# A change to a kernel

A Trainium2 kernel in raw Bass. Each change is traced through the code before it is run; then its result is given, and at the end why.

## The inputs

The reference program's inputs, by name, type and shape:

~~~text
x: float32 [64, 128, 256]
ctx_1024: float32 [64, 128, 256]
mask_BxS2_ik0: int32 [64, 128]
g_xattn: float32 [1]
g_ffn: float32 [1]
L0_xattn_Wq: float32 [256, 256]
L0_xattn_bq: float32 [256]
L0_xattn_Wk: float32 [256, 256]
L0_xattn_bk: float32 [256]
L0_xattn_Wv: float32 [256, 256]
L0_xattn_bv: float32 [256]
L0_ffn_Wg: float32 [8, 256]
L0_ffn_W1: float32 [8, 512, 256]
L0_ffn_W2: float32 [8, 256, 512]
L0_ffn_W3: float32 [8, 512, 256]
~~~

## The kernel

This version passes the check below. Parts that the changes do not touch are left out, as marked.

~~~python
from contextlib import ExitStack
import numpy as np
import concourse.bass as bass
from concourse import mybir
F32 = mybir.dt.float32
BF16 = mybir.dt.bfloat16
FP16 = mybir.dt.float16
F32R = mybir.dt.float32r
I32 = mybir.dt.int32
U32 = mybir.dt.uint32
ALU = mybir.AluOpType
ACT = mybir.ActivationFunctionType
AX_X = mybir.AxisListType.X
P = 128
D = 256
HEADS = 16
DH = 16
GB = 4
GT = GB * P
KD = D // P
VW = 32
# ... lines 22 to 24 left out
E = 8
F = 512
ROW = D + E
# ... lines 28 to 32 left out
A_K, B_K = SPLIT + 1, SPLIT + 3
# ... lines 34 to 36 left out
OT_AT = 2
R_AT, ST_AT = P, 2 * P
class Batch:
    def __init__(self, k, s, total):
        self.k, self.s, self.total = k + s // 8, s % 8, total
    def back(self, n):
        return Batch(self.k, self.s - n, self.total)
    @property
    def ok(self):
        return not isinstance(self.k, int) or 0 <= 8 * self.k + self.s < self.total
    def times(self, n, more=0):
        return self.k * (8 * n) + (self.s * n + more)
    def turn(self, ring, n, more=0):
        return self.k * (8 // ring * n) + (self.s // ring * n + more)
    @property
    def tok(self):
        return self.k * (8 * P) + self.s * P
    @property
    def j(self):
        return self.s % GB
    @property
    def group(self):
        return Group(self.k, self.s // GB, self.total // GB)
class Group:
    def __init__(self, k, p, total):
        self.k, self.p, self.total = k + p // 2, p % 2, total
    def on(self, n):
        return Group(self.k, self.p + n, self.total)
# ... lines 65 to 67 left out
    def times(self, n, more=0):
        return self.k * (2 * n) + (self.p * n + more)
    def turn(self, n, more=0):
# ... lines 71 to 77 left out
def wait(eng, sem, value):
    if not isinstance(value, int) or value > 0:
        eng.wait_ge(sem, value)
class Chain:
    def __init__(self, eng, sem, base=0, passed=None):
        self.eng, self.sem, self.base, self.n, self.passed = eng, sem, base, 0, passed
    def link(self, ins):
        ins.then_inc(self.sem, 1)
        self.n += 1
        self.eng.wait_ge(self.sem, self.base + self.n)
        if self.passed is not None and not isinstance(self.base, int):
            self.eng.sem_inc(self.passed, 1)
def attention(nc, ctx, w, x, ctx_t, mask, g_x, wq, bq, wk, bk, wv, bv, wg_t, out, rows, scores_t,
              mask_bias):
    n_tok = x.shape[0]
    NB = n_tok // P
    NG = NB // GB
# ... lines 95 to 98 left out
    def bank(name, dt=F32):
        return ctx.enter_context(nc.psum_tensor(name, [P, 512], dt))
    ident, passed = w["ident"], w["passed"]
# ... lines 102 to 107 left out
    mask_nat = sb("mask_nat", [NB, P], I32)
    bias_nat = sb("bias_nat", [NB, P], BF16)
    x_in = [sb(f"x_in{p}", [P, GB, D]) for p in range(2)]
    c_t = [sb(f"c_t{p}", [P, KD, GT]) for p in range(2)]
    mask_b = [sb(f"mask_b{p}", [P, GT], I32) for p in range(2)]
    stats1, mv1 = sb("stats1", [P, GB, 6]), sb("mv1", [P, GB, 2])
    v1, y1, t1, nm1 = sb("v1", [P, GB]), sb("y1", [P, GB]), sb("t1", [P, GB]), sb("nm1", [P, GB])
    xn, xn_t = sb("xn", [P, GB, D]), sb("xn_t", [P, KD, GT])
# ... lines 116 to 119 left out
    v_aug = [sb(f"v_aug{p}", [P, GB, HEADS, VW]) for p in range(2)]
# ... lines 121 to 125 left out
    x_res = [sb(f"x_res{p}", [P, GB, D]) for p in range(2)]
    x2 = [sb(f"x2_{p}", [P, GB, D]) for p in range(2)]
    stats2 = sb("stats2", [P, 6])
    mv2 = [sb(f"mv2_{p}", [P, GB, 2]) for p in range(2)]
    v2, y2, t2 = sb("v2", [P, GB]), sb("y2", [P, GB]), sb("t2", [P, GB])
    nm2 = sb("nm2", [P, GB])
    row = [sb(f"row{p}", [P, GB, ROW]) for p in range(2)]
    xn2_t = sb("xn2_t", [P, KD, GT])
    s_t = sb("s_t", [P, P])
    a_ps = [bank(f"a_ps{i}") for i in range(2)]
    b_ps = [bank(f"b_ps{i}") for i in range(2)]
    pv_ps = bank("pv_ps")
    f_ps = bank("f_ps")
    m_ps = bank("m_ps")
    o_ps = bank("o_ps")
    s_wq, s_wk, s_wv, s_misc = sem("s_wq"), sem("s_wk"), sem("s_wv"), sem("s_misc")
    s_ones, s_zero, s_rows1 = sem("s_ones"), sem("s_zero"), sem("s_rows1")
    s_bias, s_bias_st, s_gx = sem("s_bias"), sem("s_bias_st"), sem("s_gx")
    s_x = [sem(f"s_x{p}") for p in range(2)]
    s_c = [sem(f"s_c{p}") for p in range(2)]
    s_mv1, s_ln1, s_xn = sem("s_mv1"), sem("s_ln1"), sem("s_xn")
    s_st1 = sem("s_st1")
    f_done = sem("f_done")
    f_free = [sem(f"f_free{i}") for i in range(2)]
    q_hi, q_mid, q_lo = sem("q_hi"), sem("q_mid"), sem("q_lo")
    k_hi, k_r, k_mid, k_lo = sem("k_hi"), sem("k_r"), sem("k_mid"), sem("k_lo")
    s_q = [sem(f"s_q{p}") for p in range(2)]
    s_k = [sem(f"s_k{p}") for p in range(2)]
    a_done, max_done = sem("a_done"), sem("max_done")
    mt_done, nhi_done, nmid_done = sem("mt_done"), sem("nhi_done"), sem("nmid_done")
    s_m = [sem(f"s_m{i}") for i in range(2)]
    b_done, exp_done, pv_done, pv_out = sem("b_done"), sem("exp_done"), sem("pv_done"), sem("pv_out")
    ot_done, rd_done, ot_out, x2_done, st2_done, mv2_done, ln2 = (
        sem("ot_done"), sem("rd_done"), sem("ot_out"), sem("x2_done"), sem("st2_done"), sem("mv2_done"), sem("ln2"))
    xn2_done, xt2_done, xt2_out = sem("xn2_done"), sem("xt2_done"), sem("xt2_out")
    r_done, r_out, st_done, st_out = sem("r_done"), sem("r_out"), sem("st_done"), sem("st_out")
    s_res = [sem(f"s_res{p}") for p in range(2)]
    s_out = [sem(f"s_out{p}") for p in range(2)]
    s_row = [sem(f"s_row{p}") for p in range(2)]
    s_sc = sem("s_sc")
    def steps(eng, step):
        for g in range(4):
            for j in range(GB):
                step(eng, Batch(g // 2, 4 * (g % 2) + j, NB))
        with eng.Fori(2, NG // 2 - 1, 1) as k:
            for s in range(2 * GB):
                step(eng, Batch(k, s, NB))
        for g in range(NG - 2, NG + 4):
            for j in range(GB):
# ... lines 175 to 196 stand in the diff
            def load_const(dst, src, ready):
                sp.dma_start(dst, src).then_inc(ready, 16)
            def square(m):
                return m.rearrange("(k p) n -> p k n", p=P)
            def over_rows(v):
                return v.rearrange("(a n) -> a n", a=1).to_broadcast([P, v.shape[0]])
            def load_x(g):
                if g.ok:
                    wait(sp, s_xn, g.times(4, -4))
                    sp.sem_inc(passed, 1)
                    sp.dma_start(x_in[g.p][:], x[bass.ds(g.tok, GT), :].rearrange("(t p) d -> p t d", p=P)).then_inc(s_x[g.p], 16)
            def load_c(g):
                if g.ok:
                    wait(sp, f_done, g.times(8, -8))
                    sp.sem_inc(passed, 1)
                    wait(sp, f_free[1], g.times(4, -5))
                    sp.sem_inc(passed, 1)
                    sp.dma_start(c_t[g.p][:], ctx_t[:, bass.ds(g.tok, GT)].rearrange("(k p) t -> p k t", p=P)).then_inc(s_c[g.p], 16)
                    sp.dma_start(mask_b[g.p][:], mask.rearrange("b (a s) -> a (b s)", a=1)[:, bass.ds(g.tok, GT)].to_broadcast([P, GT])).then_inc(s_c[g.p], 16)
            def stacked(st, r):
                return st[r:SPLIT:len(Q_ROWS), :, :].rearrange("d (h k) t -> d h (k t)", k=KD)
            def flat(parts, part):
                return parts[:, part, :, :].rearrange("p k t -> p (k t)")
            def stack_q(g):
                if not g.ok:
                    return
                wait(sp, b_done, g.times(16, -16))
                for part, ready in ((HI, q_hi), (MID, q_mid), (LO, q_lo)):
                    sp.wait_ge(ready, g.times(2, 2))
                    for r, have in enumerate(Q_ROWS):
                        if have == part:
                            sp.dma_start(stacked(q_st[g.p], r), flat(q_part, part)).then_inc(s_q[g.p], 16)
            def stack_k(g):
                if not g.ok:
                    return
                wait(sp, b_done, g.times(16, -16))
                sp.sem_inc(passed, 1)
                sp.dma_start(k_st[g.p][MASK_ROW:MASK_ROW + 1, :, :],
                             mask_bias[0:1, bass.ds(g.tok, GT)].unsqueeze(1).to_broadcast([1, HEADS, GT])).then_inc(s_k[g.p], 16)
                for part, ready in ((HI, k_hi), (MID, k_mid), (LO, k_lo)):
                    sp.wait_ge(ready, g.times(2, 2))
                    for r, have in enumerate(K_ROWS):
                        if have == part:
                            sp.dma_start(stacked(k_st[g.p], r), flat(k_part, part)).then_inc(s_k[g.p], 16)
            def residual(g):
                if g.ok:
# ... lines 243 to 245 left out
            def max_rows(b):
                if b.ok:
                    sp.wait_ge(nmid_done, b.times(1, 1))
                    for i in range(2):
                        r = MAX_ROW + i
                        sp.dma_start(q_st[b.group.p][r:r + 1, :, b.j * P:(b.j + 1) * P], neg_m[b.s % 2][:, i, :]).then_inc(s_m[b.s % 2], 16)
            def store_x2(g):
                if g.ok:
                    sp.wait_ge(x2_done, g.times(4, 4))
                    sp.sem_inc(passed, 1)
                    sp.dma_start(out[bass.ds(g.tok, GT), :].rearrange("(t p) d -> p t d", p=P), x2[g.p][:]).then_inc(s_out[g.p], 16)
            def store_scores(g):
                if g.ok:
                    sp.wait_ge(r_out, g.times(1, 1))
                    sp.sem_inc(passed, 1)
                    sp.dma_start(scores_t[:, bass.ds(g.tile, P)], s_t[:]).then_inc(s_sc, 16)
            def store_rows(g):
                if g.ok:
                    sp.wait_ge(st_out, g.times(1, 1))
                    sp.sem_inc(passed, 1)
                    sp.dma_start(rows[bass.ds(g.tok, GT), :].rearrange("(t p) d -> p t d", p=P), row[g.p][:]).then_inc(s_row[g.p], 16)
            load_x(Group(0, 0, NG))
            load_const(wq_sb[:], square(wq), s_wq)
            load_const(bq_sb[:], bq, s_wq)
            load_c(Group(0, 0, NG))
            load_const(mask_nat[:], mask, s_misc)
            load_const(wk_sb[:], square(wk), s_wk)
            load_const(bk_sb[:], bk, s_wk)
            load_const(wv_sb[:], square(wv), s_wv)
            load_const(bv_sb[:], over_rows(bv), s_wv)
            load_x(Group(0, 1, NG))
            sp.wait_ge(s_ones, 1)
            for p in range(2):
                load_const(q_st[p][MASK_ROW:MASK_ROW + 1, :, :], ones_bf[:], s_rows1)
                for i in range(2):
                    load_const(k_st[p][MAX_ROW + i:MAX_ROW + i + 1, :, :], ones_bf[:], s_rows1)
            sp.wait_ge(s_bias, 1)
            sp.dma_start(mask_bias.rearrange("a (b s) -> (a b) s", s=P), bias_nat[:]).then_inc(s_bias_st, 16)
            sp.wait_ge(s_bias_st, 16)
            stack_q(Group(0, 0, NG))
            sp.wait_ge(s_zero, 3)
            load_const(wg_sb[:, :, 0:E], square(wg_t), s_misc)
            load_const(gx_raw[:], over_rows(g_x), s_misc)
            load_c(Group(0, 1, NG))
            stack_k(Group(0, 0, NG))
            def step(sp, b):
                g = b.group
                if b.j == 0:
                    residual(g)
                    load_x(g.on(2))
                    load_c(g.on(2))
# ... lines 297 to 305 stand in the diff
            steps(sp, step)
            for p in range(2):
                sp.wait_ge(s_out[p], 16 * (NG // 2))
                sp.wait_ge(s_row[p], 16 * (NG // 2))
            sp.wait_ge(s_sc, 16 * NG)
            sp.wait_ge(s_rows1, 16 * 6)
        @block.gpsimd
        def _(pool):
            for p in range(2):
                pool.memset(v_aug[p][:], 0.0).then_inc(s_zero, 1)
            pool.memset(wg_sb[:], 0.0).then_inc(s_zero, 1)
            pool.memset(ident[:], 0.0).then_inc(w["s_id"], 1)
            pool.wait_ge(w["s_id"], 1)
            pool.affine_select(out=ident[:], in_=ident[:], compare_op=ALU.not_equal, fill=1.0, base=0,
                               pattern=[[-1, P]], channel_multiplier=1).then_inc(w["s_id"], 1)
            def rsqrt(c, var, v, y, t):
                c.link(pool.tensor_scalar(v[:], var, EPS, None, ALU.add))
                c.link(pool.tensor_scalar(y[:].bitcast(I32), v[:].bitcast(I32), -0.5, MAGIC, ALU.mult, ALU.add))
                for _ in range(3):
                    c.link(pool.tensor_tensor(t[:], y[:], y[:], ALU.mult))
                    c.link(pool.tensor_tensor(t[:], t[:], v[:], ALU.mult))
                    c.link(pool.tensor_scalar(t[:], t[:], -0.5, 1.5, ALU.mult, ALU.add))
                    c.link(pool.tensor_tensor(y[:], y[:], t[:], ALU.mult))
            def scales(c, mv, v, y, t, nm):
                rsqrt(c, mv[:, :, 1], v, y, t)
                c.link(pool.tensor_tensor(t[:], mv[:, :, 0], y[:], ALU.mult))
                c.link(pool.tensor_scalar(nm[:], t[:], -1.0, None, ALU.mult))
                assert c.n == LN_OPS
            def ln1(g):
                if g.ok:
                    pool.wait_ge(s_mv1, g.times(4, 4))
                    wait(pool, s_xn, g.times(4))
                    pool.sem_inc(passed, 1)
                    scales(Chain(pool, s_ln1, g.times(LN_OPS), passed), mv1, v1, y1, t1, nm1)
            def ln2_scales(g):
                if g.ok:
                    pool.wait_ge(mv2_done, g.times(4, 4))
                    wait(pool, xn2_done, g.times(4))
                    pool.sem_inc(passed, 1)
                    scales(Chain(pool, ln2, g.times(LN_OPS), passed), mv2[g.p], v2, y2, t2, nm2)
            def split_q(g, m):
                if g.ok:
                    pool.wait_ge(q_mid, g.times(2, m + 1))
                    pool.tensor_tensor(q_part[:, LO, m, :], q_rest[:, m, :], q_part[:, MID, m, :], ALU.subtract).then_inc(q_lo, 1)
            def rest_k(g, m):
                if g.ok:
                    pool.wait_ge(k_hi, g.times(2, m + 1))
# ... lines 353 to 365 left out
            def step(pool, b):
                g = b.group
# ... lines 368 to 379 left out
        def _(act):
            def f_wait(g, u):
                act.wait_ge(f_done, g.times(8, u + 1))
            def xn_t_out(g, k):
                if g.ok:
                    f_wait(g, k)
                    act.activation(xn_t[:, k, :], f_bank(g, k)[:], ACT.Copy).then_inc(f_free[k], 1)
            def hi_q(g, m):
                if g.ok:
                    f_wait(g, 2 + m)
                    if m == 0:
                        last = g.on(-1)
                        wait(act, s_q[last.p], last.turn(Q_SENT, Q_SENT))
                    act.activation(q_part[:, HI, m, :], f_bank(g, m)[:], ACT.Identity, bias=bq_sb[:, m:m + 1]).then_inc(q_hi, 1)
            def mid_q(g, m):
                if g.ok:
                    act.wait_ge(f_free[m], g.times(4, 2))
                    act.activation(q_part[:, MID, m, :], q_rest[:, m, :], ACT.Copy).then_inc(q_mid, 1)
            def hi_k(g, m):
                if g.ok:
                    act.wait_ge(f_free[m], g.times(4, 3))
                    if m == 0:
                        last = g.on(-1)
                        wait(act, s_k[last.p], last.turn(K_SENT, K_SENT))
                    act.activation(k_part[:, HI, m, :], k_val[:, m, :], ACT.Copy).then_inc(k_hi, 1)
            def mid_k(g, m):
                if g.ok:
                    act.wait_ge(k_r, g.times(2, m + 1))
                    act.activation(k_part[:, MID, m, :], k_rest[:, m, :], ACT.Copy).then_inc(k_mid, 1)
            def normalise(g, ts):
                if g.ok:
                    act.wait_ge(s_ln1, g.times(LN_OPS, LN_OPS))
                    wait(act, f_done, g.times(8, -6))
                    act.wait_ge(s_x[g.p], g.turn(16, 16))
                    for t in ts:
                        act.activation(xn[:, t, :], x_in[g.p][:, t, :], ACT.Identity, bias=nm1[:, t:t + 1],
                                       scale=y1[:, t:t + 1]).then_inc(s_xn, 1)
            def exp(b, q):
                if b.ok:
                    act.wait_ge(b_done, b.times(4, q + 1))
                    if q == 0:
                        wait(act, pv_done, b.times(1, -1))
                    act.activation(p_t[b.s % 2][:, 4 * q:4 * q + 4, :], b_ps[q % 2][:].rearrange("p (h s) -> p h s", s=P),
                                   ACT.Exp, scale=SCALE).then_inc(exp_done, 1)
            def neg_hi(b):
                if b.ok:
                    act.wait_ge(mt_done, b.times(1, 1))
                    wait(act, s_m[b.s % 2], b.turn(2, 32))
                    act.activation(neg_m[b.s % 2][:, 0, :], m_ps[0:HEADS, 0:P], ACT.Copy, scale=-1.0).then_inc(nhi_done, 1)
            def pv_copy(b):
                if b.ok:
                    act.wait_ge(pv_done, b.times(1, 1))
                    wait(act, ot_done, b.times(1, -1))
                    act.activation(o_t[b.s % 2][:], pv_ps[:].rearrange("p (a s) -> p a s", s=P), ACT.Copy).then_inc(pv_out, 1)
            def normalise2(g, ts):
                if g.ok:
                    act.wait_ge(ln2, g.times(LN_OPS, LN_OPS))
                    wait(act, s_row[g.p], g.turn(16))
                    for t in ts:
                        act.activation(row[g.p][:, t, 0:D], x2[g.p][:, t, :], ACT.Identity, bias=nm2[:, t:t + 1],
                                       scale=y2[:, t:t + 1]).then_inc(xn2_done, 1)
            def xt2_copy(g, k):
# ... lines 442 to 448 stand in the diff
                    wait(act, s_sc, g.times(16))
                    wait(act, st_done, g.times(1))
                    act.activation(s_t[:], m_ps[:, R_AT:R_AT + P], ACT.Copy).then_inc(r_out, 1)
            act.wait_ge(s_wq, 32)
            g = Group(0, 0, NG)
            normalise(g, range(GB))
            for k in range(KD):
                xn_t_out(g, k)
            for m in range(KD):
                hi_q(g, m)
                mid_q(g, m)
            for m in range(KD):
                hi_k(g, m)
                mid_k(g, m)
            normalise(Group(0, 1, NG), range(GB))
            act.wait_ge(s_misc, 16 * 3)
            act.activation(gx[:], gx_raw[:], ACT.Tanh).then_inc(s_gx, 1)
            def step(act, b):
                g, f = b.group, b.group.on(1)
                exp(b.back(3), 3)
                if b.j == 0:
                    xn_t_out(f, 0)
                if b.j == 1:
                    hi_q(f, 0)
# ... lines 473 to 482 stand in the diff
                    normalise(g.on(2), (0, 1))
                exp(b.back(2), 0)
                exp(b.back(2), 1)
                if b.j == 1:
                    mid_q(f, 0)
                if b.j == 2:
                    mid_k(f, 0)
                if b.j == 0:
                    xn_t_out(f, 1)
                if b.j == 1:
# ... lines 493 to 505 stand in the diff
                if b.j == 2:
                    mid_k(f, 1)
            steps(act, step)
        @block.vector
        def _(dve):
            dve.memset(ones_bf[:], 1.0).then_inc(s_ones, 1)
            def stats(g, ts):
                if not g.ok:
                    return
                dve.wait_ge(s_x[g.p], g.turn(16, 16))
                wait(dve, s_ln1, g.times(LN_OPS))
                for t in ts:
                    dve.bn_stats(stats1[:, t, :], x_in[g.p][:, t, :]).then_inc(s_st1, 1)
                dve.wait_ge(s_st1, g.times(4, ts[-1] + 1))
                dve.sem_inc(passed, 1)
                for t in ts:
                    dve.bn_aggr(mv1[:, t, :], stats1[:, t, :]).then_inc(s_mv1, 1)
            def rest_q(g, m):
                if g.ok:
                    dve.wait_ge(q_hi, g.times(2, m + 1))
                    wait(dve, q_lo, g.times(2, m - 1))
                    dve.scalar_tensor_tensor(out=q_rest[:, m, :], in0=f_bank(g, m)[:], scalar=bq_sb[:, m:m + 1],
                                             in1=q_part[:, HI, m, :], op0=ALU.add, op1=ALU.subtract).then_inc(f_free[m], 1)
            def make_k(g, m):
                if g.ok:
                    dve.wait_ge(f_done, g.times(8, 5 + m))
                    dve.wait_ge(s_c[g.p], g.turn(32, 32))
                    wait(dve, k_r, g.times(2, m - 1))
                    dve.scalar_tensor_tensor(out=k_val[:, m, :], in0=f_bank(g, m)[:], scalar=bk_sb[:, m:m + 1],
                                             in1=mask_b[g.p][:], op0=ALU.add, op1=ALU.mult).then_inc(f_free[m], 1)
            def make_v(g, i):
                if g.ok:
                    dve.wait_ge(f_done, g.times(8, 7 + i))
                    if i == 0:
                        wait(dve, pv_done, g.times(4, -4))
                    for t in range(2):
                        ins = dve.tensor_tensor(v_aug[g.p][:, 2 * i + t, :, 0:DH],
                                                f_bank(g, i)[:, t * D:(t + 1) * D].rearrange("p (h d) -> p h d", d=DH),
                                                bv_sb[:].rearrange("p (h d) -> p h d", d=DH), ALU.add)
                    ins.then_inc(f_free[i], 1)
            def maximum(b, q):
                if b.ok:
                    dve.wait_ge(a_done, b.times(4, q + 1))
                    if q == 0:
                        wait(dve, mt_done, b.times(1, -1))
                    dve.tensor_reduce(m_sb[b.s % 2][:, 4 * q:4 * q + 4], a_ps[q % 2][:].rearrange("p (h s) -> p h s", s=P),
                                      AX_X, ALU.max).then_inc(max_done, 1)
            def row_scores(g):
                if g.ok:
                    dve.wait_ge(st_done, g.times(1, 1))
                    dve.tensor_copy(row[g.p][:, :, D:ROW],
# ... lines 557 to 562 left out
            def finish(b):
# ... lines 564 to 566 left out
                o = o_ps[:].rearrange("p (h v) -> p h v", v=VW)
                wait(dve, ot_out, b.times(1))
# ... lines 569 to 571 left out
                dve.tensor_tensor(o_n[:].rearrange("p (h d) -> p h d", d=DH), o[:, :, 0:DH],
                                  rden[:].unsqueeze(2).to_broadcast([P, HEADS, DH]), ALU.mult).then_inc(ot_out, 1)
                dve.wait_ge(ot_out, b.times(1, 1))
                g = b.group
                dve.wait_ge(s_res[g.p], g.turn(16, 16))
                if b.j == 0:
                    wait(dve, s_out[g.p], g.turn(16))
                    wait(dve, xn2_done, g.times(4, -4))
                dve.scalar_tensor_tensor(out=x2[g.p][:, b.j, :], in0=o_n[:], scalar=gx[:, 0:1], in1=x_res[g.p][:, b.j, :],
                                         op0=ALU.mult, op1=ALU.add).then_inc(x2_done, 1)
                dve.wait_ge(x2_done, b.times(1, 1))
                wait(dve, mv2_done, b.times(1))
                dve.bn_stats(stats2[:], x2[g.p][:, b.j, :]).then_inc(st2_done, 1)
                dve.wait_ge(st2_done, b.times(1, 1))
                wait(dve, ln2, g.times(LN_OPS, -LN_OPS))
                dve.sem_inc(passed, 1)
                dve.bn_aggr(mv2[g.p][:, b.j, :], stats2[:]).then_inc(mv2_done, 1)
            g = Group(0, 0, NG)
            stats(g, range(GB))
            dve.wait_ge(s_zero, 3)
            for p in range(2):
                dve.memset(v_aug[p][:, :, :, DH:DH + 1], 1.0).then_inc(s_zero, 1)
            dve.wait_ge(s_misc, 16)
            dve.tensor_scalar(bias_nat[:], mask_nat[:], -1.0, MASKED, ALU.add, ALU.mult).then_inc(s_bias, 1)
            dve.wait_ge(s_wq, 32)
            for m in range(KD):
                rest_q(g, m)
            dve.wait_ge(s_wk, 32)
            dve.wait_ge(s_wv, 32)
            for m in range(KD):
                make_k(g, m)
            for i in range(2):
                make_v(g, i)
            stats(Group(0, 1, NG), range(GB))
            dve.wait_ge(s_gx, 1)
            def step(dve, b):
                f = b.group.on(1)
                maximum(b, 0)
                if b.j == 1:
                    stats(b.group.on(2), range(GB))
                if b.j == 1:
                    rest_q(f, 0)
                if b.j == 2:
                    make_k(f, 0)
                if b.j == 3:
                    make_v(f, 0)
                neg_mid(b.back(1))
                maximum(b, 1)
                maximum(b, 2)
                finish(b.back(4))
                if b.j == 1:
                    rest_q(f, 1)
                if b.j == 2:
                    make_k(f, 1)
# ... lines 626 to 632 stand in the diff
        def _(pe):
            pe.wait_ge(w["s_id"], 2)
            def front(g, u):
                if not g.ok:
                    return
                i = u % 2
                ps = f_bank(g, i)
                if isinstance(g.k, int) and g.k + g.p == 0:
                    wait(pe, f_free[i], u // 2)
                elif u == 0:
                    wait(pe, f_free[0], g.times(4))
                    wait(pe, f_free[1], g.times(4))
                else:
                    pe.wait_ge(f_free[1 - i], g.times(4, (u - 1) // 2 + 1))
                if u < 2:
                    pe.wait_ge(s_xn, g.times(4, 4))
                    for t in range(GB):
                        mm = pe.transpose(ps[:, t * P:(t + 1) * P], xn[:, t, u * P:(u + 1) * P], ident[:])
                elif u < 6:
                    wt, src = (wq_sb, xn_t) if u < 4 else (wk_sb, c_t[g.p])
                    if isinstance(g.k, int):
                        pe.wait_ge(*((s_wq, 32) if u < 4 else (s_wk, 32)))
                    if u < 4:
                        pe.wait_ge(f_free[0], g.times(4, 1))
                        pe.wait_ge(f_free[1], g.times(4, 1))
                    else:
                        pe.wait_ge(s_c[g.p], g.turn(32, 32))
                    for k in range(KD):
                        mm = pe.matmul(ps[:], wt[:, k, i * P:(i + 1) * P], src[:, k, :], start=(k == 0), stop=(k == KD - 1))
                else:
                    if isinstance(g.k, int):
                        pe.wait_ge(s_wv, 32)
                    for t in range(2):
                        tok = (2 * (u - 6) + t) * P
                        for k in range(KD):
                            mm = pe.matmul(ps[:, t * D:(t + 1) * D], c_t[g.p][:, k, tok:tok + P], wv_sb[:, k, :],
                                           start=(k == 0), stop=(k == KD - 1))
                mm.then_inc(f_done, 1)
            def scores(b, q):
                if not b.ok:
                    return
                g = b.group
                if q == 0 and b.j == 0:
                    pe.wait_ge(s_q[g.p], g.turn(Q_SENT, Q_SENT))
                    pe.wait_ge(s_k[g.p], g.turn(K_SENT, K_SENT))
                wait(pe, max_done, b.times(4, q - 1))
                for i in range(4):
                    h, tok = 4 * q + i, slice(b.j * P, (b.j + 1) * P)
                    mm = pe.matmul(a_ps[q % 2][:, i * P:(i + 1) * P], q_st[g.p][0:A_K, h, tok], k_st[g.p][0:A_K, h, tok],
                                   start=True, stop=True)
                mm.then_inc(a_done, 1)
            def scores_t_(b, q):
                if not b.ok:
                    return
                g = b.group
                if q == 0:
                    pe.wait_ge(s_m[b.s % 2], b.turn(2, 32, 32))
                wait(pe, exp_done, b.times(4, q - 1))
                for i in range(4):
                    h, tok = 4 * q + i, slice(b.j * P, (b.j + 1) * P)
# ... lines 693 to 702 stand in the diff
                pe.wait_ge(exp_done, b.times(4, q + 1))
                for i in range(4):
                    h = 4 * q + i
                    mm = pe.matmul(pv_ps[VW * i:VW * (i + 1), q * P:(q + 1) * P], v_aug[b.group.p][:, b.j, h, :],
                                   p_t[b.s % 2][:, h, :], start=True, stop=True)
                if q == 3:
                    mm.then_inc(pv_done, 1)
            def m_free(b):
                use = Batch(b.k, b.s, NB).back(1)
                if use.ok:
                    pe.wait_ge(nmid_done, use.times(1, 1))
            def router(g, b):
                if g.ok:
                    pe.wait_ge(xt2_out, g.times(2, 2))
                    wait(pe, st_out, g.times(1))
                    m_free(b)
                    for k in range(KD):
                        for t in range(GB):
                            mm = pe.matmul(m_ps[VW * t:VW * (t + 1), R_AT:R_AT + P], wg_sb[:, k, :], xn2_t[:, k, t * P:(t + 1) * P],
                                           start=(k == 0), stop=(k == KD - 1))
                    mm.then_inc(r_done, 1)
            def scores_back(g, b):
                if g.ok:
                    pe.wait_ge(r_out, g.times(1, 1))
                    pe.sem_inc(passed, 1)
                    m_free(b)
                    pe.transpose(m_ps[:, ST_AT:ST_AT + P], s_t[:], ident[:]).then_inc(st_done, 1)
            def max_t(b):
                use, g = b.back(1), b.group.on(-3)
# ... lines 732 to 741 stand in the diff
                    pe.transpose(m_ps[0:HEADS, 0:P], m_sb[use.s % 2][:], ident[:]).then_inc(mt_done, 1)
# ... lines 743 to 759 stand in the diff
            pe.wait_ge(s_rows1, 16 * 6)
            pe.wait_ge(s_zero, 5)
            pe.wait_ge(s_misc, 16 * 3)
            def step(pe, b):
                g = b.group
                for q in range(4):
                    scores(b, q)
                    if q == OT_AT:
                        out_back(b)
# ... lines 769 to 787 stand in the diff
CUTS = 3
BIG = 1e30
SEARCH_CONSTS = 4 + CUTS + 4
SEL_CONSTS = SEARCH_CONSTS + 17
def select(nc, ctx, w, scores_t, sh):
    n_tok = scores_t.shape[1] * GB
    CAP = n_tok // E
    ST = CAP // P
    T = n_tok // P
    TP = 2 * T
    EP = E // 2
    def sb(name, shape, dt=F32):
        return ctx.enter_context(nc.sbuf_tensor(name, shape, dt))
    def sem(name):
        return ctx.enter_context(nc.semaphore(name))
    sc = sb("sc", [P, n_tok // CHUNKS])
    ts = sb("ts", [TP, EP, P])
    same, before, group = sb("same", [P, P]), sb("before", [TP, TP]), sb("group", [TP, TP])
    slot = sb("slot", [P, CAP])
    slot_of = sb("slot_of", [P, ST])
    ones_row, ones = sb("ones_row", [1, P]), sb("ones", [TP, P])
    part_max, part_min = sb("part_max", [P, 1]), sb("part_min", [P, 1])
    ends, spread = sb("ends", [1, 2, E]), sb("spread", [1, 2, P])
    junk = sb("junk", [P, CUTS, n_tok // CHUNKS], BF16)
    cut = [sb(f"cut{p}", [P, CUTS + 1]) for p in range(2)]
    ge = [sb(f"ge{p}", [P, CUTS + 1]) for p in range(2)]
    step = [sb(f"step{p}", [P, 1]) for p in range(2)]
    nth, cnt, passes = sb("nth", [P, CUTS]), sb("cnt", [P, CUTS]), sb("passes", [P, 1])
    high, lo_hi = sb("high", [P, CUTS + 1]), sb("lo_hi", [P, 2])
    parity, pair, by_pair = sb("parity", [P, 2, T]), sb("pair", [P, EP]), sb("by_pair", [P, EP, 2])
    top = sb("top", [1, E])
    th = sb("th", [TP, EP, 2])
    above, tied, place = sb("above", [TP, EP, P]), sb("tied", [TP, EP, P]), sb("place", [TP, EP, P])
    n_above, left = sb("n_above", [TP, EP]), sb("left", [TP, EP])
    chosen, count = sb("chosen", [TP, EP, P]), sb("count", [TP, EP, P])
    start, end = sb("start", [TP, EP]), sb("end", [TP, EP])
    upto = sb("upto", [TP, EP, P + 1], FP16)
    tile_no = sb("tile_no", [TP, 1])
    under = [t[:].rearrange("p a s -> p (a s)").bitcast(FP16)[:, 0:CAP] for t in (above, tied, place)]
    hot = sb("hot", [TP, EP, CAP], FP16)
    cnt_junk = [sb(f"cnt_junk{i}", [P, P]) for i in range(2)]
    pos = sb("pos", [P, E * ST])
    tot_ps, small_ps, g_ps = sh["banks"][0], sh["banks"][1], sh["banks"][2:6]
    idx_all, neg_top, s_pos = sh["idx_all"], sh["neg_top"], sh["s_pos"]
    s_sc, s_ts, s_e = sem("s_sc2"), sem("s_ts"), sem("s_e2")
    s_pm, s_bound = sem("s_pm"), sem("s_bound")
    s_top_t, s_top, s_top_b = sem("s_top_t"), sem("s_top"), sem("s_top_b")
# ... lines 835 to 839 left out
    def sync(sp):
# ... lines 841 to 843 left out
        for b in range(2):
            for t in range(GB):
                sp.dma_start(ts[b * T + t:(b + 1) * T:GB, :, :], by_tile[b, t, :, 0:EP, :]).then_inc(s_ts, 16)
    def gpsimd(pool):
# ... lines 848 to 862 left out
        c.link(pool.memset(group[:], 1.0))
        c.link(pool.affine_select(out=group[:, 0:T], in_=group[:, 0:T], compare_op=ALU.is_ge, fill=0.0,
                                  base=T - 1, pattern=[[0, T]], channel_multiplier=-1))
        c.link(pool.affine_select(out=group[:, T:TP], in_=group[:, T:TP], compare_op=ALU.is_ge, fill=0.0,
                                  base=-T, pattern=[[0, T]], channel_multiplier=1))
        c.link(pool.affine_select(out=before[:], in_=group[:], compare_op=ALU.is_ge, fill=0.0, base=-1,
# ... lines 869 to 884 left out
    def vector(dve):
# ... lines 886 to 951 left out
        dve.wait_ge(s_ts, 16 * 2 * GB)
# ... lines 953 to 992 left out
    def tensor(pe):
        pe.wait_ge(s_e, SEARCH_CONSTS)
        pe.wait_ge(s_pm, 2)
        for i, part in enumerate((part_max, part_min)):
            mm = pe.transpose(small_ps[0:1, i * P:(i + 1) * P], part[:], w["ident"][:])
        mm.then_inc(s_top_t, 1)
        pe.wait_ge(s_top, 2)
        pe.matmul(small_ps[:, 0:E], ones_row[:], top[:], start=True, stop=True)
        for i in range(2):
            mm = pe.matmul(small_ps[:, E + i:E + i + 1], spread[:, i, :], ones_row[:, 0:1], start=True, stop=True)
        mm.then_inc(s_top_b, 1)
# ... lines 1004 to 1011 left out
        pe.matmul(small_ps[0:TP, 0:EP], group[:], n_above[:], start=True, stop=False)
# ... lines 1013 to 1025 left out
def experts(nc, ctx, w, rows, g_f, w1_t, w3_t, w2_t, out, sh):
# ... lines 1027 to 1029 left out
    SPAN = CAP // HT
    TT = SPAN // P
# ... lines 1032 to 1073 left out
    class Expert:
        def __init__(self, k, p):
            self.k, self.p = k + p // 2, p % 2
        def on(self, n):
            return Expert(self.k, self.p + n)
# ... lines 1079 to 1081 left out
        def times(self, n, more=0):
            return self.k * (2 * n) + (self.p * n + more)
        def turn(self, n, more=0):
            return self.k * n + more
    def weights_split(eng, e, n):
        if e.ok:
            if isinstance(e.k, int) and e.k == 0 and e.p == 0:
                eng.wait_ge(w_lo_first, n)
            else:
                eng.wait_ge(w_lo_done, e.times(3, n - 3))
    def over(eng, step):
        for p in range(2):
            step(Expert(0, p))
        with eng.Fori(1, E // 2 - 1, 1) as k:
# ... lines 1096 to 1148 left out
    def scalar(act):
# ... lines 1150 to 1160 left out
        def product_hi(e, n):
# ... lines 1162 to 1164 left out
            act.activation(hid_hi[n // FT][:, n % FT, :], act_h[n % 4][:], ACT.Copy).then_inc(hid_hi_done, 1)
        def y_copy(e, st):
# ... lines 1167 to 1169 left out
            act.activation(y[st][:], y_ps[st % 2][:, 0:D], ACT.Copy, scale=weight[e.p][:, st:st + 1]).then_inc(y_out, 1)
        def weights_hi(e, i):
            if e.ok:
                act.wait_ge(s_w[e.p], e.turn(48, 48))
# ... lines 1174 to 1177 left out
                act.activation(w_hi[e.p][i][:], (w1, w3, w2)[i][e.p][:], ACT.Copy).then_inc(w_hi_done, 1)
        def tokens_hi(e, i):
            if e.ok:
# ... lines 1181 to 1183 left out
                act.activation(x_hi[e.p][:, k, h * SPAN:(h + 1) * SPAN], t_ps[i % 2][:, 0:SPAN], ACT.Copy).then_inc(x_hi_done, 1)
# ... lines 1185 to 1203 left out
    def vector(dve):
# ... lines 1205 to 1208 left out
        def list_of(e):
            if e.ok:
                wait(dve, s_xg[e.p], e.turn(16 * ST))
# ... lines 1212 to 1218 left out
        def raw(e):
            if e.ok:
                i = e.times(1)
                dve.wait_ge(s_xg[e.p], e.turn(16 * ST, 16 * ST))
# ... lines 1223 to 1281 left out
    def tensor(pe):
        pe.wait_ge(s_one, 1)
        pe.wait_ge(s_pos, E * ST)
        def transposes(e, i):
            if e.ok:
                k, h = i % KD, i // KD
                if i == 0:
                    pe.wait_ge(s_xg[e.p], e.turn(16 * ST, 16 * ST))
                wait(pe, t_out, e.times(TRANS, i - 1))
                for t in range(TT):
                    mm = pe.transpose(t_ps[i % 2][:, t * P:(t + 1) * P], xg[e.p][:, h * TT + t, k * P:(k + 1) * P], w["ident"][:])
                mm.then_inc(t_done, 1)
# ... lines 1294 to 1298 left out
        def products(ps, e, i, f, h):
            passes = [(w_, x_, k) for k in range(KD) for w_, x_ in ((w_hi, x_hi), (w_hi, x_lo), (w_lo, x_hi))]
            for n, (w_, x_, k) in enumerate(passes):
                mm = pe.matmul(ps[:, 0:SPAN], w_[e.p][i][:, k, f], x_[e.p][:, k, h * SPAN:(h + 1) * SPAN],
                               start=(n == 0), stop=(n == len(passes) - 1))
            return mm
# ... lines 1305 to 1313 left out
        def down(e, st):
# ... lines 1315 to 1321 left out
            for n, (h_, w_, f) in enumerate(passes):
                mm = pe.matmul(y_ps[st % 2][:, 0:D], h_[h][:, f, t], w_[e.p][2][:, f, :], start=(n == 0), stop=(n == len(passes) - 1))
            mm.then_inc(y_done, 1)
# ... lines 1325 to 1338 left out
def build(nc, x, ctx_t, mask, g_x, g_f, wq, bq, wk, bk, wv, bv, wg_t, w1_t, w3_t, w2_t, out):
    n_tok = x.shape[0]
    rows = nc.dram_tensor("rows_scratch", (n_tok, ROW), F32, kind="Internal").ap()
    scores_t = nc.dram_tensor("scores_scratch", (P, n_tok // GB), F32, kind="Internal").ap()
    mask_bias = nc.dram_tensor("mask_scratch", (1, n_tok), BF16, kind="Internal").ap()
    with ExitStack() as whole:
        w = {"ident": whole.enter_context(nc.sbuf_tensor("ident", [P, P], F32)),
             "s_id": whole.enter_context(nc.semaphore("s_id")),
             "passed": whole.enter_context(nc.semaphore("passed"))}
# ... lines 1348 to 1351 left out
def choose_and_run(nc, ctx, w, rows, scores_t, g_f, w1_t, w3_t, w2_t, out):
# ... lines 1353 to 1363 left out
    with nc.Block() as block:
        @block.sync
        def _(sp):
# ... lines 1367 to 1369 left out
        def _(pool):
# ... lines 1371 to 1373 left out
        def _(act):
            run["scalar"](act)
        @block.vector
        def _(dve):
# ... lines 1378 to 1380 left out
        def _(pe):
# ... lines 1382 to 1422 left out
~~~

## The check

Each version is built for the chip and then run in the instruction-level simulator with its race detector on. The run must end, and the outputs must be finite and agree with the reference within bounds. A version can fail by a data race, a semaphore race, a deadlock, NaN or inf, wrong values, a read of memory that it has not written, or a refusal by the build. The simulator fills memory that was never written with NaN and refuses most reads of bytes that still belong to an earlier tile. The race detector takes semaphore waits and drains, with what follows from them, as order. Queue order serves between TensorE's matmuls and transposes, except in the row-tile case below; on another engine it does not order a compute instruction's write after an earlier compute instruction's read, whatever the distance. It also counts as data races, when nothing orders them, two engines on one PSUM bank and 32-partition quadrant, reads included; two matmuls from different row tiles of one tiling mode into one bank and quadrant; and two Pool instructions in which different Q7 cores both read or both write the same 16 partitions, the cores being counted from each operand's start partition. A wait on an engine's compute instruction covers its earlier compute instructions. Most reads of SBUF or PSUM bytes last written under another tensor's name are refused, padding included.

## Change 1, to the kernel above

~~~diff
--- before.py
+++ after.py
@@ -175,22 +175,6 @@
                 step(eng, Batch(g // 2, 4 * (g % 2) + j, NB))
     def f_bank(g, i):
         return m_ps if i == 1 and isinstance(g.k, int) and g.k == 0 and g.p == 0 else f_ps
-    O_USES = sorted([((j, OT_AT), "ot", j) for j in range(GB)]
-                    + [((3, 0), "xt", 0), ((0, 0), "xt", 1)])
-    O_LAG = {("xt", 0): 2, ("xt", 1): 3}
-    def o_free(eng, g, q, j):
-        at = [x[0] for x in O_USES].index((j, q))
-        for back in range(1, 4 * len(O_USES)):
-            i, turn = (at - back) % len(O_USES), (at - back) // len(O_USES)
-            (_, what, n) = O_USES[i]
-            if what == "ot":
-                use = Batch(g.k, 4 * g.p + n + 4 * turn, NB).back(4)
-                if use.ok:
-                    return wait(eng, ot_out, use.times(1, 1))
-            else:
-                use = g.on(turn - O_LAG[what, n])
-                if use.ok:
-                    return wait(eng, xt2_out, use.times(2, n + 1))
     with nc.Block() as block:
         @block.sync
         def _(sp):
@@ -297,9 +281,9 @@
                 if b.j == 1:
                     store_x2(g.on(-2))
                 if b.j == 2:
-                    store_scores(g.on(-3))
                     stack_q(g.on(1))
                 if b.j == 3:
+                    store_scores(g.on(-3))
                     store_rows(g.on(-3))
                     stack_k(g.on(1))
                 max_rows(b.back(1))
@@ -442,7 +426,7 @@
                 if g.ok:
                     act.wait_ge(xt2_done, g.times(2, k + 1))
                     wait(act, r_done, g.times(1))
-                    act.activation(xn2_t[:, k, :], o_ps[:], ACT.Copy).then_inc(xt2_out, 1)
+                    act.activation(xn2_t[:, k, :], pv_ps[:], ACT.Copy).then_inc(xt2_out, 1)
             def router_out(g):
                 if g.ok:
                     act.wait_ge(r_done, g.times(1, 1))
@@ -473,10 +457,8 @@
                 if b.j == 2:
                     hi_k(f, 0)
                 neg_hi(b.back(1))
-                if b.j == 0:
-                    xt2_copy(g.on(-3), 1)
-                if b.j == 3:
-                    xt2_copy(g.on(-2), 0)
+                if b.j < 2:
+                    xt2_copy(g.on(-3), b.j)
                 if b.j == 2:
                     normalise2(g.on(-2), (0, 1))
                 if b.j == 3:
@@ -493,13 +475,13 @@
                     hi_q(f, 1)
                 if b.j == 2:
                     hi_k(f, 1)
-                if b.j == 2:
+                if b.j == 3:
                     normalise2(g.on(-2), (2, 3))
                 if b.j == 3:
                     normalise(g.on(2), (2, 3))
                 exp(b.back(2), 2)
                 pv_copy(b.back(3))
-                if b.j == 0:
+                if b.j == 1:
                     router_out(g.on(-3))
                 if b.j == 1:
                     mid_q(f, 1)
@@ -626,7 +608,7 @@
                 if b.j == 3:
                     make_v(f, 1)
                 maximum(b, 3)
-                if b.j == 1:
+                if b.j == 2:
                     row_scores(b.group.on(-3))
             steps(dve, step)
         @block.tensor
@@ -693,10 +675,12 @@
                     mm = pe.matmul(b_ps[q % 2][:, i * P:(i + 1) * P], k_st[g.p][0:B_K, h, tok], q_st[g.p][0:B_K, h, tok],
                                    start=True, stop=True)
                 mm.then_inc(b_done, 1)
-            def values(b, q):
+            def values(b, q, back):
                 if not b.ok:
                     return
                 if q == 0:
+                    if b.j in (1, 2) and back.ok:
+                        pe.wait_ge(xt2_out, back.times(2, b.j))
                     pe.wait_ge(f_free[1], b.group.times(4, 4))
                     pe.wait_ge(f_free[0], b.group.times(4, 4))
                     wait(pe, pv_out, b.times(1))
@@ -732,10 +716,10 @@
                 if use.ok:
                     if isinstance(use.k, int) and use.k + use.s == 0:
                         pe.wait_ge(f_free[1], 4)
-                    if b.j == 1 and g.ok:
+                    if b.j == 2 and g.ok:
                         pe.wait_ge(r_out, g.times(1, 1))
                         pe.sem_inc(passed, 1)
-                    if b.j == 2 and g.ok:
+                    if b.j == 3 and g.ok:
                         pe.wait_ge(st_out, g.times(1, 1))
                     wait(pe, nmid_done, use.times(1))
                     pe.wait_ge(max_done, use.times(4, 4))
@@ -743,17 +727,20 @@
             def out_back(b):
                 use = b.back(4)
                 if use.ok:
-                    o_free(pe, b.group, OT_AT, b.j)
+                    wait(pe, ot_out, use.times(1))
                     pe.wait_ge(pv_out, use.times(1, 1))
                     for a in range(4):
                         mm = pe.transpose(o_ps[:, a * P:(a + 1) * P], o_t[use.s % 2][:, a, :], ident[:])
                     mm.then_inc(ot_done, 1)
-            def xn2_back(g, k, at):
-                if g.ok:
-                    o_free(pe, *at)
+            def xn2_back(g, k, b):
+                if g.ok:
+                    last = b.back(4)
+                    pe.wait_ge(pv_out, last.times(1, 1) if last.ok else NB)
+                    if k == 1 and not b.back(3).ok:
+                        pe.wait_ge(xt2_out, g.times(2, 1))
                     pe.wait_ge(xn2_done, g.times(4, 4))
                     for t in range(GB):
-                        mm = pe.transpose(o_ps[:, t * P:(t + 1) * P], row[g.p][:, t, k * P:(k + 1) * P], ident[:])
+                        mm = pe.transpose(pv_ps[:, t * P:(t + 1) * P], row[g.p][:, t, k * P:(k + 1) * P], ident[:])
                     mm.then_inc(xt2_done, 1)
             for u in range(8):
                 front(Group(0, 0, NG), u)
@@ -769,19 +756,17 @@
                     scores_t_(*((b.back(2), q - 1) if q else (b.back(3), 3)))
                     if q == 2:
                         for i in range(4):
-                            values(b.back(3), i)
-                        if b.j == 0:
+                            values(b.back(3), i, g.on(-3))
+                        if b.j == 1:
                             router(g.on(-3), b)
-                        if b.j == 1:
+                        if b.j == 2:
                             scores_back(g.on(-3), b)
                     if q in (0, 2):
                         front(g.on(1), 2 * b.j + q // 2)
                     if q == 0:
                         max_t(b)
-                    if (b.j, q) == (3, 0):
-                        xn2_back(g.on(-2), 0, (g, q, b.j))
-                    if (b.j, q) == (0, 0):
-                        xn2_back(g.on(-3), 1, (g, q, b.j))
+                    if q == 0 and b.j < 2:
+                        xn2_back(g.on(-3), b.j, b)
             steps(pe, step)
 CHUNKS = P // E
 ROUNDS = 14
~~~

### Trace

1. Hunks in order.
- O_USES, O_LAG and o_free are removed, and with them the computed waits on ot_out and xt2_out.
- SP: store_scores(g-3) moves from j=2 to j=3.
- ACT xt2_copy reads pv_ps instead of o_ps.
- ACT: xt2_copy for k=0,1 now runs at j=0,1 on g-3. It ran at j=3 on g-2 and j=0 on g-3.
- ACT: normalise2 (2,3) moves j=2 to 3, and router_out j=0 to 1.
- DVE: row_scores moves j=1 to 2.
- PE values gains `back` and a wait on xt2_out.
- PE max_t: the r_out wait moves to j=2, the st_out wait to j=3.
- PE out_back waits ot_out >= use. xn2_back writes pv_ps with waits on pv_out, xt2_out and xn2_done.
- PE step: router moves to j=1, scores_back to j=2, xn2_back to q=0 of j=0,1.

2. o_ps. Its only remaining writer is out_back, in step b for use=b-4. `wait(pe, ot_out, use.times(1))` needs finish of use-1, which increments ot_out with its tensor_tensor reading o_ps. The first use waits for 0, which is skipped rightly. The printed reads in finish precede that increment on DVE. The bank has no other printed user, so removing o_free is covered.

3. pv_ps, entry into xn2_back. At step b, q=0, PE has last issued values(b-4), during step b-1. `pe.wait_ge(pv_out, last.times(1, 1) ...)` needs pv_copy(b-4), issued at the end of ACT step b-1. Example: b=12, g=3, h=0: last=8, pv_out >= 9. In the tail, b=NB+4 gives last=NB, not ok, so the bound is NB, which is exactly the final count. It can be met.

4. pv_ps, exit from xn2_back. Can values overwrite before ACT copies? In outer step j=0, values gets batch b-3, whose j is 1; the wait is xt2_out >= 2h+1. In outer j=1 the inner j is 2; the wait is 2h+2. These are exactly the two copies. Outer j=2,3 give inner j=3,0 and need nothing. For h=0 at b=12: values(9) waits 1; at b=13 values(10) waits 2. Inside Fori k=2, s=0: inner batch k=1, s=5, j=1, the same arithmetic.

5. pv_ps, transpose against transpose. k=1 at j=1 follows values of j=0, which waited on copy 0. In group NG, values at j=0 is batch NB-3, still ok; at j=1 b-3=NB-2 is ok, so no extra wait is taken and none is needed. In group NG+1, values returns early; k=1 has `not b.back(3).ok` and waits 2h+1. What guards k=0 of group NG+2 (h=NG-1) against copy 1 of NG-2? It has no xt2_out wait of its own. PE passed router(NG-2) at (NG+1, j=1, q=2), and that has `pe.wait_ge(xt2_out, g.times(2, 2))`, the full 2(NG-2)+2. For k=0 of NG+1, values(NB-2) waited on copy 1 of NG-3. All ordered.

6. Accumulation bits. The values matmuls and fp32 transposes each stand alone on their columns; values uses start=True. By the Trainium skill's PSUM page, first_mm clears bits and not data, so neighbouring columns survive. All use 128 rows, so no two row tiles meet in the bank.

7. m_ps in the middle. Step j=1: max_t writes columns 0:P, neg_hi and neg_mid read, then router at q=2 calls m_free: nmid_done >= b. ACT router_out reads; max_t at j=2 waits r_out >= h+1 before writing. scores_back at j=2 waits r_out and m_free; row_scores on DVE reads; max_t at j=3 waits st_out >= h+1. That keeps ACT, DVE and PE apart on this bank. Neg_mid's own lines are left out, but m_free leaned on nmid_done already.

8. m_ps in the tail: does moving router to j=1 lose m_free? At b=NB+1, use=NB is not ok, so m_free waits for nothing; formerly b=NB gave use=NB-1. The last max transpose, of NB-1, was issued at b=NB and may still be being read by ACT and DVE. Before router at q=2, PE runs scores_t_(b-2=NB-1, 0) at q=1, whose `pe.wait_ge(s_m[b.s % 2], b.turn(2, 32, 32))` needs both max_rows DMAs of NB-1. SP issued them after `sp.wait_ge(nmid_done, b.times(1, 1))`. So nmid_done >= NB is implied, transitively, and the loss is covered. scores_back at NB+2 has r_out; later routers wait st_out >= h. No max transpose follows.

9. Deadlock, j=0. PE q=0: front u=0, max_t, xn2_back, needing pv_out from ACT step b-1 and xn2_done 4h+4 from ACT at j=2,3 of the previous group. ACT: exp(b-3,3), xn_t_out(f,0), neg_hi, xt2_copy 0; each waits on PE q=0 work, and r_done >= h is from the previous group. PE values at q=2 waits on that copy. ACT xn_t_out(f,1) comes later than the copy. No cycle.

10. Deadlock, j=1 to 3. At j=1 ACT does hi_q(f,0), neg_hi, copy 1, exps, hi_q(f,1), pv_copy, router_out. hi_q(f,1) needs front u=3, which PE issues after values and router; those need copy 1, nmid_done of b-1 and st_out, all earlier. router_out needs s_sc >= 16h, stored by SP at j=3 of the previous group, and st_done >= h. mid_q(f,1) comes after router_out, but only stack_q at SP j=2 needs it. At j=2 scores_back waits r_out from ACT j=1, then DVE row_scores ends that step; SP at j=3 takes r_out and st_out. No cycle.

11. Pool. ln2_scales waits `xn2_done, g.times(4)`, and the last normalise2 pair now lands at j=3, behind normalise(g+2,(0,1)), which needs s_ln1. Could Pool hold ln1 behind that? Its step order is in lines 368 to 379, left out; ACT's normalise2 at j=2 only needs ln2 by then. This cannot be settled on the printed lines.

12. Other buffers. row[p]: transposes of h finish before scores_back(h), then row_scores, st_out, store_rows; normalise2(h+2) waits s_row. row_scores writes D:ROW, disjoint from 0:D that PE reads. xn2_t: copies wait r_done >= h. s_t: router_out waits s_sc and st_done, so the later store is still respected. x2: finish for group h waits xn2_done >= 4h-4, produced at group h, j=3, before finish's step at group h+1. y2 and nm2 are held by the Pool wait. store_scores at j=3 reads s_t unchanged.

13. Operands: pv_ps is [P,512] F32, like o_ps; ACT reads 512 columns into xn2_t[:, k, :] of 512. The last group NG-1 has router, scores_back and both stores in steps of NG+2, within the range up to NG+3.

14. Weighing. No printed access is unordered, and every count matches. The riskiest new access is router's write to m_ps at b=NB+1 with an empty m_free, closed by the s_m wait in scores_t_; beside it stands the xn2_back write to pv_ps, closed by pv_out and the xt2_out waits. The remaining doubt is Pool's unseen order. The forecast is that the version passes.

Verdict before the run: it passes the check (chance of passing: 88 in 100).

### Result

The version passed the check. It also gave the right result on a Trainium2 chip.

## Why change 1 passed

A near version failed with a data race:

~~~text
PsumBankConflict: PSUM bank conflict (core 0): Activation READ(pv_ps) and the earlier PE WRITE(pv_ps) both use PSUM bank 4, partitions 0-31, and nothing orders them: the earlier instruction is PE instruction #4022 and engine Activation is only synchronized with PE instructions through #4018.
Prior Instruction I-7041 :  PE Matmult out=[dt.float32@pv_ps_set+384:[[512, 128], [1, 128]]] in=[dt.float32@ident_set:[[128, 128], [1, 128]], dt.float32@row0_set+920:[[1056, 128], [1, 128]]] start_tensor_calc=True stop_tensor_calc=True is_transpose=True tile_size=(128, 128) tile_position=(0, 0)  update:S[xt2_done]++1
[cut]
~~~

From that version to this one:

~~~diff
--- before.py
+++ after.py
@@ -736,6 +736,7 @@
                 if g.ok:
                     last = b.back(4)
-                    if last.ok:
-                        pe.wait_ge(pv_out, last.times(1, 1))
+                    pe.wait_ge(pv_out, last.times(1, 1) if last.ok else NB)
+                    if k == 1 and not b.back(3).ok:
+                        pe.wait_ge(xt2_out, g.times(2, 1))
                     pe.wait_ge(xn2_done, g.times(4, 4))
                     for t in range(GB):
~~~

The weakest place is the tail, in `xn2_back` with k=1. In steady state, `values` sits between the two transpose sets of a group. Its `pe.wait_ge(xt2_out, back.times(2, b.j))` makes PE wait for ScalarE's copy of the first set. From b=NB+3, b-3 is past the last batch and `values` returns early. In group NG+1 the k=1 transposes of h=NG-2 are therefore held only by `if k == 1 and not b.back(3).ok` and its wait for xt2_out >= 2h+1.

The near version lacked that wait. Its message names a PE transpose from `row0_set+920`. A row block is 264 wide and 3·264+128=920, so this is t=3, k=1. With NG even, row0 is group NG-2. The reader was synchronized through #4018, four transposes before #4022, so it is likely `xt2_copy(g, 0)`.

The other added wait, pv_out >= NB, is already implied there. xn2_done >= 4h+4 comes from `normalise2` at step NB+3, after `pv_copy` of NB-1 at NB+2.

The deciding rule is the checker's and also the PSUM page's: two engines may not use one bank and quadrant unordered.

The trace in hindsight. Step 5 decided it: it found that `values` returns early in group NG+1 and that the new k=1 wait of 2h+1 takes over. Steps 3 and 4 recount correctly.

One false step is 10, "only stack_q at SP j=2 needs it": `split_q` on Pool also waits on `q_mid`. That adds no cycle in the printed lines.

Step 11 left Pool's order open because the lines are left out; the pass settles that no deadlock arises. Step 2 relies partly on unprinted lines of `finish`, and step 7 on those of `neg_mid`. The run raised no race there.

To carry over. When work moves into a PSUM bank whose ordering comes from waits inside another helper, check the tail steps where that helper returns early, and find the wait that orders the next write after the last read there.
